# A change to a kernel

A Trainium2 kernel in raw Bass. Each change is traced through the code before it is run; then its result is given, and at the end why.

## The inputs

From the reference program:

~~~python
kernel_name = 'mk_adaln_d1_jaxref_r8_2fb051'
~~~

The reference program's inputs, by name, type and shape:

~~~text
L0_attn_x: float32 [4, 1024, 128]
L0_attn_Wq: float32 [128, 128]
L0_attn_bq: float32 [128]
L0_attn_Wk: float32 [128, 128]
L0_attn_bk: float32 [128]
L0_attn_Wv: float32 [128, 128]
L0_attn_bv: float32 [128]
L0_attn_Wo: float32 [128, 128]
L0_attn_bo: float32 [128]
L0_ffn_wqkv: float32 [2, 128, 1536]
L0_ffn_q_scale: float32 [2, 64]
L0_ffn_k_scale: float32 [2, 64]
L0_ffn_wo: float32 [2, 512, 128]
L0_ffn_ln_g: float32 [2, 128]
L0_ffn_ln_b: float32 [2, 128]
L0_ffn_w1: float32 [2, 128, 682]
L0_ffn_b1: float32 [2, 682]
L0_ffn_w2: float32 [2, 341, 128]
L0_ffn_b2: float32 [2, 128]
L0_c: float32 [4, 128]
L0_wmod: float32 [128, 768]
~~~

## The kernel

This version passes the check below. Parts that the changes do not touch are left out, as marked.

~~~python
from contextlib import ExitStack
from itertools import chain
import numpy as np
import concourse.bass as bass
from concourse import mybir
F32 = mybir.dt.float32
BF16 = mybir.dt.bfloat16
ALU = mybir.AluOpType
ACT = mybir.ActivationFunctionType
AX = mybir.AxisListType
P = 128
B, N, D = 4, 1024, 128
H, HD = 16, 8
TOK = B * N
CH = 512
NCH = TOK // CH
TPC = CH // P
TPB = N // P
GH = 4
NG = H // GH
PAIRS = H // 2
# ... lines 22 to 27 stand in the diff
VW = 2 * HD
ATT_SCALE = float(1.0 / np.sqrt(np.float32(HD)))
EPS = 1e-5
LH, LD = 8, 64
INNER = LH * LD
WINDOW = 64
HID = 341
HCH = ((0, 128), (128, 128), (256, HID - 256))
DEPTH = 2
TILES = DEPTH * B * TPB
CHUNKS = DEPTH * NCH
LAYER = TILES // DEPTH
V_RING = 5
QK_SCALE = 8.0
ROOT_HALF = float(np.sqrt(0.5))
# ... lines 43 to 65 stand in the diff
    after(sp, t["inverse_saved"], 16 * b)
    rows = t["head_rows"].rearrange("j (h k d) n -> k (j h) d n", h=GH, k=4)
    sp.dma_start(t["den"][:, :], rows[1, :, 0, b * N:(b + 1) * N].rearrange("g (a n) -> g a n", n=P)
                 ).then_inc(t["den_loaded"], 16)
    sp.dma_start(t["xa"][:, b, 1:N + 1], rows[0, :, :, b * N:(b + 1) * N]).then_inc(t["heads_loaded"], 16)
def save_inverse(sp, t, b):
    sp.wait_ge(t["inverse_ready"], b + 1)
    sp.dma_start(t["inverse_rows"][b].rearrange("h (a n) -> (h a) n", n=P), t["inverse"][:, :]
                 ).then_inc(t["inverse_saved"], 16)
def spread_inverse(sp, t, b):
    sp.wait_ge(t["inverse_saved"], 16 * b + 16)
    after(sp, t["context_ready"], b)
    src = t["inverse_rows"][b].rearrange("h (a n) -> h a n", a=1).broadcast_to((H, HD, N))
    sp.dma_start(t["inverse_all"][:, :], src).then_inc(t["inverse_loaded"], 16)
def guess_inverse(nc, act, t, b):
    act.wait_ge(t["den_loaded"], 16 * b + 16)
    after(act, t["inverse_saved"], 16 * b)
    nc.scalar.activation(t["inverse"][:, :], t["den"][:, :], ACT.Ln).then_inc(t["den_logged"], 1)
    act.wait_ge(t["den_logged"], b + 1)
    nc.scalar.activation(t["inverse"][:, :], t["inverse"][:, :], ACT.Exp, scale=-1.0).then_inc(t["den_guessed"], 1)
def refine_inverse(nc, pool, t, b):
    pool.wait_ge(t["den_guessed"], b + 1)
    den, inverse = t["den"][:, :], t["inverse"][:, :]
    nc.gpsimd.tensor_tensor(den, den, inverse, ALU.mult).then_inc(t["den_step"], 1)
    pool.wait_ge(t["den_step"], 2 * b + 1)
    nc.gpsimd.tensor_scalar(den, den, -1.0, 2.0, ALU.mult, ALU.add).then_inc(t["den_step"], 1)
    pool.wait_ge(t["den_step"], 2 * b + 2)
    nc.gpsimd.tensor_tensor(inverse, inverse, den, ALU.mult).then_inc(t["inverse_ready"], 1)
def divide_context(nc, pool, t, b):
    pool.wait_ge(t["heads_loaded"], 16 * b + 16)
    pool.wait_ge(t["inverse_loaded"], 16 * b + 16)
    heads = t["xa"][:, b, 1:N + 1]
    nc.gpsimd.tensor_tensor(heads, heads, t["inverse_all"][:, :], ALU.mult).then_inc(t["context_ready"], 1)
def store_last(sp, t):
    sp.wait_ge(t["out_kept"], 2 * NG * B + 1)
    sp.dma_start(t["head_rows"][NG - 1, :, (B - 1) * N + CH:B * N], t["head_out"][:, 1, :]
                 ).then_inc(t["out_placed"][1], OUT_INC)
def prep_phase(nc, t, dram):
    with ExitStack() as ctx:
        def sb(name, shape, dt=F32):
# ... lines 106 to 112 stand in the diff
        silu_c = sb("silu_c", [P, B])
        c_exp = sb("c_exp", [P, B])
        c_den = sb("c_den", [P, B])
        c_rec = sb("c_rec", [P, B])
        gate_sign = sb("gate_sign", [P, 2, B])
        gate_neg = sb("gate_neg", [P, 2, B])
        gate_abs = sb("gate_abs", [P, 2, B])
        banks = [ctx.enter_context(nc.psum_tensor(f"prep{i}", [P, CH], F32)) for i in range(8)]
        bank_q, bank_cv, bank_k, bank_x, bank_var = banks[0:2], banks[2:4], banks[4:6], banks[6], banks[7]
        ps_mod = bank_q[0]
        identity_loaded = sem("identity_loaded")
# ... lines 124 to 130 stand in the diff
        c_exp_ready = sem("c_exp_ready")
        mod_ready = sem("mod_ready")
        mod_step = sem("mod_step")
        bias_ready = sem("bias_ready")
        x_turned = sem("x_turned")
        x_kept = sem("x_kept")
        centred = sem("centred")
        squared = sem("squared")
        var_ready = sem("var_ready")
        log_ready = sem("log_ready")
        rstd_ready = sem("rstd_ready")
        normed_ready = sem("normed_ready")
        h_ready = sem("h_ready")
        qk_ready = sem("qk_ready")
        v_ready = sem("v_ready")
        high_ready = sem("high_ready")
        rest_ready = sem("rest_ready")
        mid_ready = sem("mid_ready")
        low_ready = t["low_ready"]
        v_kept = sem("v_kept")
        x_dram = dram["L0_attn_x"].rearrange("b (t p) d -> p (b t) d", p=P)
        c_consts = [(t["c_t"][:, :], dram["L0_c"].rearrange("b d -> d b")), (t["wmod"][:, :], dram["L0_wmod"])]
        consts = [
            (t["wv"][:, :], dram["L0_attn_Wv"]),
            (t["wq"][:, :], dram["L0_attn_Wq"]),
            (t["wk"][:, :], dram["L0_attn_Wk"]),
            (t["wo"][:, :], dram["L0_attn_Wo"]),
        ] + [(t["bias4"][:, i:i + 1], dram[f"L0_attn_{n}"].rearrange("(p a) -> p a", a=1))
             for i, n in enumerate(("bq", "bk", "bv", "bo"))]
        def columns(m):
# ... lines 161 to 168 stand in the diff
            for dst, src in c_consts:
                sp.dma_start(dst, src, allow_slow_non_contiguous=True).then_inc(c_loaded, 16)
            load_x(1)
            for dst, src in consts:
# ... lines 173 to 185 stand in the diff
            nc.gpsimd.memset(t["eps_col"][:, :], EPS).then_inc(consts_set, 1)
            nc.gpsimd.memset(t["k_stack"][:, :, :], 1.0).then_inc(k_clear, 1)
            for m in range(NCH):
                for w in range(2):
                    mid, low = t["qk_parts"][:, w, 1, columns(m)], t["qk_parts"][:, w, 2, columns(m)]
                    pool.wait_ge(mid_ready, 2 * m + w + 1)
                    nc.gpsimd.tensor_tensor(low, rest[:, m % 2, w], mid, ALU.subtract).then_inc(low_ready, 1)
        def prepare_act(act):
            def square(m):
                act.wait_ge(centred, m + 1)
                after(act, normed_ready, m - 1)
                nc.scalar.activation(rstd[:, m % 2], bank_cv[m % 2][:, :], ACT.Square).then_inc(squared, 1)
            def root(m):
                act.wait_ge(var_ready, m + 1)
                nc.scalar.activation(rstd[:, m % 2], bank_var[:, :], ACT.Ln, bias=t["eps_col"][:, :]
                                     ).then_inc(log_ready, 1)
                act.wait_ge(log_ready, m + 1)
                nc.scalar.activation(rstd[:, m % 2], rstd[:, m % 2], ACT.Exp, scale=-0.5).then_inc(rstd_ready, 1)
            def keep_high(m):
                for w, bank in enumerate((bank_q[m % 2], bank_k[m % 2])):
                    act.wait_ge(qk_ready, 2 * m + w + 1)
                    nc.scalar.activation(t["qk_parts"][:, w, 0, columns(m)], bank[:, :], ACT.Identity,
                                         bias=t["bias4"][:, w:w + 1]).then_inc(high_ready, 1)
            def keep_mid(m):
                for w in range(2):
                    act.wait_ge(rest_ready, 2 * m + w + 1)
                    nc.scalar.activation(t["qk_parts"][:, w, 1, columns(m)], rest[:, m % 2, w], ACT.Copy
                                         ).then_inc(mid_ready, 1)
# ... lines 214 to 228 left out
        def prepare_dve(dve):
# ... lines 230 to 237 left out
            def gates():
# ... lines 239 to 246 left out
                for n, s in enumerate((2, 5)):
# ... lines 248 to 252 left out
                for n, s in enumerate((2, 5)):
# ... lines 254 to 256 left out
                for n, s in enumerate((2, 5)):
# ... lines 258 to 263 left out
            def keep_x(m):
                dve.wait_ge(x_turned, m + 1)
                nc.vector.tensor_copy(t["x_t"][:, columns(m)], bank_x[:, :]).then_inc(x_kept, 1)
# ... lines 267 to 276 left out
            def keep_v(m):
                dve.wait_ge(v_ready, m + 1)
                nc.vector.tensor_copy(t["v_all"][:, m * TPC:(m + 1) * TPC, :],
                                      bank_cv[m % 2][:, :].rearrange("p (t f) -> p t f", t=TPC)).then_inc(v_kept, 1)
            def remainders(m):
                for w, bank in enumerate((bank_q[m % 2], bank_k[m % 2])):
                    dve.wait_ge(high_ready, 2 * m + w + 1)
                    after(dve, low_ready, 2 * (m - 2) + w + 1)
                    nc.vector.scalar_tensor_tensor(out=rest[:, m % 2, w], in0=bank[:, :],
                                                   scalar=t["bias4"][:, w:w + 1],
                                                   in1=t["qk_parts"][:, w, 0, columns(m)],
                                                   op0=ALU.add, op1=ALU.subtract).then_inc(rest_ready, 1)
            keep_x(0)
            modulation()
            keep_x(1)
            dve.wait_ge(const_loaded, 16 * len(consts))
            gates()
            nc.vector.tensor_copy(t["identity_bf"][:, :], t["identity"][:, :])
            modulate(0)
            keep_x(2)
            for m in range(NCH):
                keep_v(m)
                if m + 1 < NCH:
                    modulate(m + 1)
                remainders(m)
                if m + 3 < NCH:
# ... lines 303 to 312 stand in the diff
                after(pe, v_kept, m - 1)
                nc.tensor.matmul(bank_cv[m % 2][:, :], t["center"][:, :], t["x_t"][:, columns(m)],
                                 start=True, stop=True).then_inc(centred, 1)
            def variance(m):
                pe.wait_ge(squared, m + 1)
                after(pe, log_ready, m)
                nc.tensor.matmul(bank_var[:, :], t["mean"][:, :], rstd[:, m % 2], start=True, stop=True
                                 ).then_inc(var_ready, 1)
            def project_v(m):
                pe.wait_ge(h_ready, m + 1)
                for k in range(TPC):
                    mm = nc.tensor.matmul(bank_cv[m % 2][:, k * P:(k + 1) * P], h_mod[:, m % 2, k * P:(k + 1) * P],
                                          t["wv"][:, :], start=True, stop=True)
                mm.then_inc(v_ready, 1)
            def project_q(m):
                after(pe, rest_ready, 2 * (m - 2) + 1)
                nc.tensor.matmul(bank_q[m % 2][:, :], t["wq"][:, :], h_mod[:, m % 2], start=True, stop=True
                                 ).then_inc(qk_ready, 1)
            def project_k(m):
                after(pe, rest_ready, 2 * (m - 2) + 2)
# ... lines 333 to 338 left out
            turn_x(1)
            pe.wait_ge(consts_set, 3)
            variance(0)
            centre(1)
            pe.wait_ge(silu_step, 3)
            pe.wait_ge(const_loaded, 16 * len(consts))
            for s in range(6):
                nc.tensor.matmul(ps_mod[:, s * B:(s + 1) * B], t["wmod"][:, s * D:(s + 1) * D], silu_c[:, :],
                                 start=True, stop=True)
            nc.tensor.matmul(ps_mod[:, 6 * B:6 * B + 1], t["wo"][:, :], t["bias4"][:, 2:3],
                             start=True, stop=True).then_inc(mod_ready, 1)
            turn_x(2)
            for m in range(NCH):
                project_v(m)
                if m + 1 < NCH:
                    variance(m + 1)
                project_q(m)
                project_k(m)
                if m + 2 < NCH:
                    centre(m + 2)
# ... lines 359 to 364 stand in the diff
    QT = CH // P
    BLOCKS = 2 * KT
    POS = QT * GH
    VALUES_AT = 2
    TURN = VALUES_AT + GH * 5
    SLOTS = KT * GH + 1
    LEAD = KT + 4
    LAG = 2
    RING = 4
    BANKS = 3
    ROWS_INC = 16 * GH
    HEADS = (0, 2, 1, 3)
    FIRST_AT = 6
    with ExitStack() as ctx:
        def sb(name, shape, dt=F32):
            return ctx.enter_context(nc.sbuf_tensor(name, shape, dt))
        def sem(name):
            return t["first_scope"].enter_context(nc.semaphore(name))
        probs = sb("probs", [P, RING, GH, CH])
        row_max, max_rest, zeros, max_parts, max_rows = (t[name] for name in (
# ... lines 385 to 391 left out
        ps_max = [ctx.enter_context(nc.psum_tensor(f"ps_max{i}", [P, 2, CH], F32)) for i in range(2)]
        ps_score = [ctx.enter_context(nc.psum_tensor(f"ps_score{i}", [P, CH], F32)) for i in range(BANKS)]
        ps_out = ctx.enter_context(nc.psum_tensor("ps_out", [P, CH], F32))
# ... lines 395 to 398 left out
        stacked = t["stacked"]
        v_placed = [sem(f"v_placed{j}") for j in range(NG)]
# ... lines 401 to 407 left out
        bank_read = sem("bank_read")
        values_done = sem("values_done")
        out_kept = sem("out_kept")
        bank_ready = sem("bank_ready")
# ... lines 412 to 414 left out
        def slot_at(n, i, final):
            c, at = n // KT, GH * (n % KT) + i
            return c, at + (at >= TURN and not (final and c))
# ... lines 418 to 421 left out
                return None
            return (g, 1) if n < KT else (g + 1, 0)
        LOADS = [(t["wqkv"][:, :, :], dram["L0_ffn_wqkv"].rearrange("l p n -> p l n")),
                 (t["wout"][:, :, :, :].rearrange("p l c n -> p (l c) n"),
                  dram["L0_ffn_wo"].rearrange("l (c p) n -> p (l c) n", p=P)),
                 (t["w1"][:, :, :], dram["L0_ffn_w1"].rearrange("l p n -> p l n")),
                 (rope[:, :, :, :, :].rearrange("p a t w d -> p (a t w d)"), dram["rope"]),
                 (masks_in[:, :], dram["masks"]),
                 (t["b2"][:, :], dram["L0_ffn_b2"].rearrange("l p -> p l")),
                 (t["ln_g"][:, :], dram["L0_ffn_ln_g"].rearrange("l p -> p l")),
                 (t["ln_b"][:, :], dram["L0_ffn_ln_b"].rearrange("l p -> p l"))]
        for c, (at, n) in enumerate(HCH):
            LOADS.append((t["w2"][0:n, :, c], dram["L0_ffn_w2"][:, at:at + n].rearrange("l p n -> p l n")))
            for k in range(2):
                LOADS.append((t["b1"][0:n, :, k, c],
                              dram["L0_ffn_b1"][:, HID * k + at:HID * k + at + n].rearrange("l p -> p l")))
        for w, name in enumerate(("L0_ffn_q_scale", "L0_ffn_k_scale")):
            src = dram[name].rearrange("(a l) d -> a l d", a=1)
            for swapped, to, at, n in ((0, 0, 0, LD), (1, 0, LD // 2, LD // 2), (1, LD // 2, 0, LD // 2)):
                LOADS.append((scales[:, w, swapped, :, to:to + n], src[:, :, at:at + n].broadcast_to((P, DEPTH, n))))
# ... lines 442 to 450 stand in the diff
                else:
                    sp.wait_ge(bank_read, used(g, 0, TURN) if c else used(g - 1, 1, TURN))
                for h in range(GH):
                    at, own = HALF * (h % 2) + SROWS, MROWS * TPC * h
                    sp.dma_start(t["q_stack"][at:at + MROWS, 2 * j + h // 2, c * CH:(c + 1) * CH],
                                 max_rows[own:own + MROWS * TPC, c, :]).then_inc(rows_placed[c], 16)
            def place_out(b, g, j, c):
                sp.wait_ge(out_kept, 2 * g + (c + 2))
                sp.dma_start(t["head_rows"][j, :, bass.ds(b * N + c * CH, CH)], head_out[:, c, :]
                             ).then_inc(out_placed[c], 16)
            place_rows(0, 0, 0)
            def batch(b, first=False, last=False):
                for j in range(NG):
                    g = NG * b + j
                    final = last and j == NG - 1
                    if not (first and j == 0):
                        place_out(*((b, g - 1, j - 1) if j else (b - 1, g - 1, NG - 1)), 1)
                    place_rows(g, j, 1)
                    if b and j == 1:
                        save_inverse(sp, t, b - 1)
                    if not final:
                        place_rows(g + 1, (j + 1) % NG, 0)
                    if b and j == 0:
                        load_heads(sp, t, b - 1)
                    if b and j == 1:
                        spread_inverse(sp, t, b - 1)
                    if first:
                        for dst, src in LOADS[7 * j:7 * j + 7]:
# ... lines 479 to 484 stand in the diff
            for b in range(1, B - 1):
                batch(b)
            batch(B - 1, last=True)
        def attend_pool(pool):
            prepare["pool"](pool)
            def place_v(b, j):
                nc.gpsimd.tensor_copy(
                    t["v_slots"][:, j, :, :, 0:HD],
                    t["v_all"][:, bass.ds(b * TPB, TPB), GH * HD * j:GH * HD * (j + 1)]
                    .rearrange("p t (h d) -> p t h d", h=GH)).then_inc(v_placed[j], 1)
            def negative_parts(g, c):
                step = 4 * (2 * g + c)
                pool.wait_ge(max_taken, 2 * POS * g + POS * (c + 1))
                high, mid, low = (max_parts[:, c, :, k, :] for k in range(MROWS))
                nc.gpsimd.tensor_tensor(high, zeros[:, :, :], row_max[:, c], ALU.subtract).then_inc(part_step, 1)
                pool.wait_ge(part_step, step + 1)
                nc.gpsimd.tensor_tensor(max_rest[:, c], row_max[:, c], high, ALU.add).then_inc(part_step, 1)
                pool.wait_ge(part_step, step + 2)
                nc.gpsimd.tensor_tensor(mid, zeros[:, :, :], max_rest[:, c], ALU.subtract).then_inc(part_step, 1)
                pool.wait_ge(part_step, step + 3)
# ... lines 505 to 507 left out
            def add_bias(b):
                x = t["x_t"][:, b * N:(b + 1) * N]
# ... lines 510 to 515 left out
            for j in range(NG):
# ... lines 517 to 519 left out
            def batch(b, last):
                for j in range(NG):
                    g = NG * b + j
# ... lines 523 to 528 left out
                    if not (last and j == NG - 1):
                        for c in range(2):
                            negative_parts(g + 1, c)
                    if b == 1 and j == 0:
# ... lines 533 to 535 left out
                        for l in range(DEPTH):
                            for part in range(2):
                                for w in range(2):
                                    nc.gpsimd.tensor_tensor(
                                        t["table"][:, l, part, :, w, :], rope[:, part, :, w, :],
                                        scales[:, w, part, l:l + 1, :].broadcast_to((P, TPB, LD)), ALU.mult
# ... lines 542 to 548 left out
        def attend_act(act):
# ... lines 550 to 562 left out
            def batch(b, first=False, last=False):
                for j in range(NG):
                    g = NG * b + j
                    final = last and j == NG - 1
                    for n in range(BLOCKS):
# ... lines 568 to 580 left out
                        for i, h in enumerate(HEADS):
                            rows = turned(n, i, g, final)
                            if rows is not None:
                                keep_rows(*rows, used(g, n // KT, TURN))
# ... lines 585 to 588 left out
                            if i == 1 and n % KT == LAG - 1 and not (first and j == 0 and n < KT):
                                keep_out(g if n >= KT else g - 1, 0 if n >= KT else 1)
            keep_rows(0, 0, 1)
            batch(0, first=True)
# ... lines 593 to 595 left out
            keep_out(NG * B - 1, 1)
        def attend_dve(dve):
# ... lines 598 to 601 left out
            def first_pass(g):
                for c in range(2):
                    for k in range(POS):
                        q, pair, par = tile_at(k)
                        h = 2 * pair + par
# ... lines 607 to 612 left out
            def batch(b, last):
                for j in range(NG):
                    g = NG * b + j
                    if not (last and j == NG - 1):
# ... lines 617 to 629 left out
        def attend_pe(pe):
            prepare["pe"](pe)
            def first_pass(g, j, b, begin, end, first=False):
                for c in range(2):
                    for k in range(POS):
                        if not begin <= KT * c + k // 2 < end:
                            continue
                        if not first or c or k >= 2:
                            pe.wait_ge(max_taken, 2 * POS * g + (POS * c + k - 1))
                        if not c and not k:
                            pe.wait_ge(stacked[j], FILL_INC * b + FILL_INC)
                        q, pair, par = tile_at(k)
                        q += c * QT
                        rows = slice(HALF * par, HALF * par + SROWS)
                        for half in range(2):
                            if half:
                                yield
                            mm = nc.tensor.matmul(ps_max[k % 2][:, half, :],
                                                  t["q_stack"][rows, 2 * j + pair, q * P:(q + 1) * P],
                                                  t["k_stack"][rows, 2 * j + pair, half * CH:(half + 1) * CH],
                                                  start=True, stop=True)
                        mm.then_inc(max_scores, 1)
# ... lines 652 to 659 left out
            def scores(g, j, n, i, final, first):
                h = HEADS[i]
                pair, par = h // 2, h % 2
                c, slot = slot_at(n, i, final)
                if not first or c or slot >= 2:
                    pe.wait_ge(bank_read, used(g, c, slot - BANKS))
                rows = slice(HALF * par, HALF * par + HROWS)
                k = n % KT
                nc.tensor.matmul(ps_score[slot % BANKS][:, :],
                                 t["k_stack"][rows, 2 * j + pair, k * P:(k + 1) * P],
                                 t["q_stack"][rows, 2 * j + pair, c * CH:(c + 1) * CH],
                                 start=True, stop=True).then_inc(bank_ready, 1)
            def values(g, j, n, half, final=False):
                c, k = divmod(n, KT)
                cols = slice(half * CH // 2, (half + 1) * CH // 2)
# ... lines 675 to 678 left out
                for h in range(GH):
                    mm = nc.tensor.matmul(ps_out[32 * h:32 * h + VW, cols], t["v_slots"][:, j, k, h, :],
                                          probs[:, n % RING, h, cols], start=(k == 0 and half == 0),
                                          stop=(k == KT - 1 and half == 1))
                if half:
                    mm.then_inc(values_done, 1)
            def batch(b, first=False, last=False):
                for j in range(NG):
                    g = NG * b + j
                    final = last and j == NG - 1
                    ahead = first_pass(g, j, b, LEAD, BLOCKS)
                    if not final:
                        ahead = chain(ahead, first_pass(g + 1, (j + 1) % NG, b + (j + 1) // NG, 0, LEAD))
                    pe.wait_ge(v_placed[j], b + 1)
                    def weigh(n, half):
                        if n >= LAG:
                            values(g, j, n - LAG, half, final)
                        elif not (first and j == 0):
                            values(g - 1, (j - 1) % NG, BLOCKS + n - LAG, half)
                    for n in range(BLOCKS):
# ... lines 699 to 701 left out
                        for i in range(GH):
                            rows = turned(n, i, g, final)
                            if rows is not None:
                                turn_rows(*rows, used(g, n // KT, TURN - BANKS))
# ... lines 706 to 709 left out
                            scores(g, j, n, i, final, first and j == 0)
# ... lines 711 to 713 left out
                        if final and n == FIRST_AT:
                            pe.wait_ge(max_taken, 2 * POS * NG * B)
# ... lines 716 to 728 left out
            for _ in first_pass(0, 0, 0, 0, KT + 2, first=True):
# ... lines 730 to 733 left out
            batch(0, first=True)
# ... lines 735 to 737 left out
            for n in range(BLOCKS - LAG, BLOCKS):
                for half in range(2):
                    values(NG * B - 1, NG - 1, n, half, True)
        return {"sp": attend_sp, "pool": attend_pool, "act": attend_act, "dve": attend_dve, "pe": attend_pe}
def after(engine, sem, count):
    if not (isinstance(count, int) and count <= 0):
        engine.wait_ge(sem, count)
def transformer_phase(nc, t, out, attend):
    with ExitStack() as ctx:
        def sb(name, shape, dt=F32):
            return ctx.enter_context(nc.sbuf_tensor(name, shape, dt))
        def sem(name):
            return ctx.enter_context(nc.semaphore(f"layer_{name}"))
# ... lines 751 to 763 left out
        k_t = sb("k_t", [P, 4, WINDOW + N])
# ... lines 765 to 767 left out
        probs = sb("f_probs", [P, 2, LH, P])
# ... lines 769 to 780 left out
        in_sq, in_rstd = t["xb"][:, 3, 1:CH + 1], t["xb"][:, 3, CH + 1:N + 1]
        ps_qk = ctx.enter_context(nc.psum_tensor("ps_qk", [P, 2 * INNER], F32))
        ps_turn = ctx.enter_context(nc.psum_tensor("ps_turn", [P, 2 * INNER], F32))
        ps_sim = ctx.enter_context(nc.psum_tensor("ps_sim", [P, 2, 512], F32))
# ... lines 785 to 821 left out
        mid_ready = sem("mid_ready")
# ... lines 823 to 854 left out
        def chunk(s, offset):
            c, late = divmod(s - offset, TPC)
            return c if late == 0 and 0 <= c < CHUNKS else None
        def early(s, offset):
            c, late = divmod(s - offset, TPC)
            return c if late == 0 and 0 < c < NCH else None
        def place(c):
            l, rest = divmod(c, NCH)
            b, par = divmod(rest, 2)
            return l, b, par, 1 + par * CH
        def layer_buffers(l):
            return (t["xa"], t["xb"]) if l == 0 else (t["xb"], t["xa"])
        def own_rows(n):
            return shifted[:, (n // TPC) % 2, (n % TPC) * P:(n % TPC + 1) * P]
# ... lines 869 to 871 left out
        rows = unit[:, 0, :].rearrange("p (i n) -> p i n", i=2)
# ... lines 873 to 875 left out
        def _(sp):
            def shift(c):
                l, b, par, at = place(c)
                src = layer_buffers(l)[0]
# ... lines 880 to 883 left out
                after(sp, qk_done, TPC * (c - 1))
                after(sp, v_done, TPC * (c - 1))
                for lo in (0, 64):
                    first = par * CH + (lo == 0)
                    sp.dma_start(shifted[lo:lo + 64, c % 2, :], src[lo:lo + 64, b, first:first + CH]
                                 ).then_inc(shift_ready[c % 2], 16)
            def mix_values(n):
# ... lines 891 to 894 left out
                for dst, src in ((v_mix[0:64, ahead], v_aug[64:P, i]), (v_mix[64:P, i], v_aug[0:64, i])):
                    sp.dma_start(dst, src).then_inc(v_mixed[n % 2], 16)
# ... lines 897 to 909 left out
            for m in range(NCH):
                sp.wait_ge(o_kept, m + 1)
                sp.dma_start(out_v[:, m * TPC:(m + 1) * TPC, :], rows[:, m % 2].rearrange("p (t d) -> p t d", d=D)
# ... lines 913 to 916 left out
        def _(pe):
            def project_v(n):
                if n % TPC == 0:
                    c = n // TPC
# ... lines 921 to 928 left out
            def project_qk(n):
                if n % TPC == 0:
                    c = n // TPC
                    pe.wait_ge(shift_ready[c % 2], 32 * (c // 2 + 1))
                after(pe, unit_ready, n)
                for w in range(2):
                    mm = nc.tensor.matmul(ps_qk[:, w * INNER:(w + 1) * INNER], own_rows(n),
                                          wqkv[:, n // LAYER, w * INNER:(w + 1) * INNER], start=True, stop=True)
                mm.then_inc(qk_done, 1)
            def turn_qk(n):
# ... lines 939 to 941 left out
                if n < 23:
                    after(pe, in_logged, min((n + 10) // TPC, NCH))
# ... lines 944 to 946 left out
                for k in range(8):
                    mm = nc.tensor.transpose(ps_turn[:, k * P:(k + 1) * P], turned[:, n % 2, k * P:(k + 1) * P],
                                             t["identity"][:, :])
                mm.then_inc(turn_done, 1)
            def similarity(n):
# ... lines 952 to 957 left out
                for win in range(2):
                    for bank in range(2):
                        at = slice(64 * bank, 64 * bank + 64)
                        mask = masks[at, 1 if i == 0 and win == 0 else 0, :]
                        nc.tensor.matmul(ps_sim[64 * win:64 * win + 64, bank, :], t["identity_bf"][at, at],
                                         mask.rearrange("p (a k) -> p a k", a=1).broadcast_to((64, 4, P)),
                                         start=True, stop=False, skip_group_check=True)
                for h in range(LH):
                    at = slice(64 * (h % 2), 64 * (h % 2) + 64)
                    for win in range(2):
                        first = P * i + WINDOW * win
                        mm = nc.tensor.matmul(ps_sim[64 * win:64 * win + 64, h % 2, (h // 2) * P:(h // 2 + 1) * P],
                                              q_t[at, n % 2, h // 2, 64 * win:64 * win + 64],
                                              k_t[at, h // 2, first:first + P],
                                              start=False, stop=True, skip_group_check=True)
                mm.then_inc(sim_done, 1)
            def turn_probs(n):
# ... lines 975 to 977 left out
                if n >= TILES - 3:
                    after(pe, in_logged, min((n + 11) // TPC, NCH))
# ... lines 980 to 982 left out
                for h in range(LH):
                    mm = nc.tensor.transpose(ps_turn[:, h * P:(h + 1) * P], probs[:, n % 2, h, :],
                                             t["identity"][:, :])
                mm.then_inc(probs_turned, 1)
            def weigh_values(n):
# ... lines 988 to 994 left out
                for h in range(LH):
# ... lines 996 to 998 left out
                    mm = nc.tensor.matmul(out[64:P], probs_t[:, n % 2, h, 64:P], v_aug[:, i, h, :],
                                          start=True, stop=True)
                mm.then_inc(values_done, 1)
            def turn_heads(n):
# ... lines 1003 to 1008 left out
                for k in range(4):
                    mm = nc.tensor.transpose(ps_o[:, k * P:(k + 1) * P], heads[:, n % 2, k * P:(k + 1) * P],
                                             t["identity"][:, :])
                mm.then_inc(heads_turned, 1)
            def project_out(c):
                l = place(c)[0]
                pe.wait_ge(heads_kept, TPC * c + TPC)
                after(pe, hidden_ready[0], c)
                if c < 5:
# ... lines 1018 to 1023 left out
                    after(pe, mid_ready, c)
                for k in range(4):
                    mm = nc.tensor.matmul(ps_out, wout[:, l, k, :], heads_t[:, k, :],
                                          start=(k == 0), stop=(k == 3))
                mm.then_inc(out_projected, 1)
            def centre(c):
                pe.wait_ge(mid_ready, c + 1)
                after(pe, mid_ready, c + 1)
# ... lines 1032 to 1044 left out
            def gate0(c):
                at, width = HCH[0]
                pe.wait_ge(mid_h_ready, c + 1)
                after(pe, mid_normed, c + 1)
                nc.tensor.matmul(ps_gate[0][0:width, :], w1[:, place(c)[0], HID + at:HID + at + width], mid_h[:, :],
                                 start=True, stop=True).then_inc(gate_done[0], 1)
            def gate1(c):
                at, width = HCH[1]
# ... lines 1053 to 1055 left out
                nc.tensor.matmul(ps_gate[1][0:width, :], w1[:, place(c)[0], HID + at:HID + at + width], mid_h[:, :],
                                 start=True, stop=True).then_inc(gate_done[1], 1)
            def gate2(c):
                at, width = HCH[2]
                pe.wait_ge(mid_h_ready, c + 1)
                after(pe, gate_kept[1], c + 1)
                nc.tensor.matmul(ps_gate[2][0:width, :], w1[:, place(c)[0], HID + at:HID + at + width], mid_h[:, :],
                                 start=True, stop=True).then_inc(gate_done[2], 1)
            def linear0(c):
                at, width = HCH[0]
                pe.wait_ge(mid_h_ready, c + 1)
                after(pe, gate_kept[2], c + 1)
                nc.tensor.matmul(ps_linear[0][0:width, :], w1[:, place(c)[0], at:at + width], mid_h[:, :],
                                 start=True, stop=True).then_inc(linear_done[0], 1)
            def linear1(c):
                at, width = HCH[1]
# ... lines 1072 to 1079 left out
                nc.tensor.matmul(ps_linear[1][0:width, :], w1[:, place(c)[0], at:at + width], mid_h[:, :],
                                 start=True, stop=True).then_inc(linear_done[1], 1)
            def linear2(c):
                at, width = HCH[2]
                pe.wait_ge(mid_h_ready, c + 1)
                after(pe, hidden_ready[1], c + 1)
                nc.tensor.matmul(ps_linear[2][0:width, :], w1[:, place(c)[0], at:at + width], mid_h[:, :],
                                 start=True, stop=True).then_inc(linear_done[2], 1)
            def project_down(c):
# ... lines 1089 to 1091 left out
                for k, (at, width) in enumerate(HCH):
                    mm = nc.tensor.matmul(ps_down, w2[0:width, place(c)[0], k, :], hidden[0:width, k, :],
                                          start=(k == 0), stop=(k == 2))
                mm.then_inc(down_done, 1)
            def turn_rows(m):
# ... lines 1097 to 1100 left out
                for k in range(TPC):
                    mm = nc.tensor.transpose(ps_rows[:, m % 2, k * P:(k + 1) * P], totals[:, m % 2, k * P:(k + 1) * P],
                                             t["identity"][:, :])
                mm.then_inc(o_turned, 1)
# ... lines 1105 to 1115 left out
            def centre_in(c):
                pe.wait_ge(x_updated, c + 1)
                after(pe, hidden_ready[0], c - 3)
                if c < 4:
# ... lines 1120 to 1125 left out
                    after(pe, mid_ready, c - 3)
                nc.tensor.matmul(ps_in, t["center"][:, :], t["x_t"][:, c * CH:(c + 1) * CH], start=True, stop=True
                                 ).then_inc(in_centred, 1)
            def variance_in(c):
                pe.wait_ge(in_squared, c + 1)
                after(pe, probs_kept, TPC * c - 7)
                if c < 2:
                    after(pe, in_logged, c)
                    after(pe, q_kept, TPC * c - 6)
# ... lines 1135 to 1138 left out
            pe.wait_ge(t["out_kept"], 2 * NG * B + 1)
# ... lines 1140 to 1184 left out
        def _(act):
# ... lines 1186 to 1222 left out
            def keep_heads(n):
                act.wait_ge(heads_turned, n + 1)
                if n == 0:
                    for c in range(2):
                        act.wait_ge(t["out_placed"][c], OUT_INC * NG * B + 1)
                after(act, out_projected, n // TPC)
                nc.scalar.activation(heads_t[:, :, (n % TPC) * P:(n % TPC + 1) * P],
# ... lines 1230 to 1250 left out
            def keep_gate(c, k):
                l, (at, width) = place(c)[0], HCH[k]
# ... lines 1253 to 1266 left out
            def keep_rows(m):
# ... lines 1268 to 1271 left out
                nc.scalar.activation(rows[:, m % 2], ps_rows[:, m % 2], ACT.Copy).then_inc(o_kept, 1)
# ... lines 1273 to 1328 left out
        def _(dve):
# ... lines 1330 to 1379 left out
            def add_out(c):
                l, b, par, at = place(c)
                x_in = layer_buffers(l)[0]
                dve.wait_ge(out_projected, c + 1)
                nc.vector.tensor_tensor(x_mid[0:64, par, 0:CH], ps_out[0:64, :], x_in[0:64, b, at:at + CH], ALU.add)
                nc.vector.tensor_tensor(x_mid[64:P, par, 1:CH + 1], ps_out[64:P, :], x_in[64:P, b, at:at + CH],
                                        ALU.add).then_inc(mid_ready, 1)
                if par == 0:
                    dve.wait_ge(mid_ready, c + 1)
# ... lines 1389 to 1399 left out
            def gated_hidden(c, k):
                l, (at, width) = place(c)[0], HCH[k]
# ... lines 1402 to 1406 left out
            def add_down(c):
                l, b, par, at = place(c)
                x_res = layer_buffers(l)[1]
                dve.wait_ge(down_done, c + 1)
                for lo, first in ((0, 0), (64, 1)):
                    op = nc.vector.scalar_tensor_tensor(
                        out=x_res[lo:lo + 64, b, at:at + CH], in0=ps_down[lo:lo + 64, :],
                        scalar=b2[lo:lo + 64, l:l + 1], in1=x_mid[lo:lo + 64, par, first:first + CH],
# ... lines 1415 to 1430 left out
            def modulate_in(c):
                b, at = c // 2, 1 + (c % 2) * CH
# ... lines 1433 to 1435 left out
                nc.vector.tensor_scalar(t["xa"][:, b, at:at + CH], ps_in, t["mod"][:, 4, b:b + 1],
                                        t["mod"][:, 3, b:b + 1], ALU.mult, ALU.add).then_inc(input_ready, 1)
            attend["dve"](dve)
            dve.wait_ge(t["out_kept"], 2 * NG * B + 1)
# ... lines 1440 to 1484 left out
        def _(pool):
            def rope(n):
                i, l = n % TPB, n // LAYER
                x = unit[:, n % 2, :].rearrange("p (w h d) -> p w h d", w=2, d=LD)
                cos, sin = (table[:, l, part, i].rearrange("p w (a d) -> p w a d", a=1) for part in range(2))
# ... lines 1490 to 1510 left out
def build(nc, dram, out):
    with ExitStack() as whole:
        t = {}
        def sb(name, shape, dt=F32, scope=whole):
            t[name] = scope.enter_context(nc.sbuf_tensor(name, shape, dt))
        sb("identity", [P, P])
        sb("identity_bf", [P, P], BF16)
        sb("center", [P, P])
        sb("mean", [P, P])
        sb("eps_col", [P, 1])
        sb("c_t", [P, B])
        sb("mod", [P, 6, B])
        sb("wo_bv", [P, 1])
        sb("ga_bias", [P, B])
        sb("bias4", [P, 4])
        sb("wo", [D, D])
        sb("x_t", [P, TOK])
        sb("wqkv", [D, DEPTH, 3 * INNER])
        sb("wout", [P, DEPTH, INNER // P, D])
        sb("w1", [D, DEPTH, 2 * HID])
        sb("w2", [P, DEPTH, 3, D])
        sb("b1", [P, DEPTH, 2, 3])
        sb("b2", [P, DEPTH])
        sb("ln_g", [P, DEPTH])
# ... lines 1535 to 1541 stand in the diff
            t[name] = whole.enter_context(nc.semaphore(name))
        for name in ("attn_projected", "x_updated", "in_centred", "in_squared", "in_var_ready", "in_logged",
                     "in_rstd_ready", "in_scaled", "input_ready"):
            t[name] = whole.enter_context(nc.semaphore(name))
        t["out_placed"] = [whole.enter_context(nc.semaphore(f"out_placed{c}")) for c in range(2)]
        t["inverse_rows"] = nc.dram_tensor("inverse_rows", (B, H, N), F32, kind="Internal").ap()
        t["head_rows"] = nc.dram_tensor("head_rows", (NG, P, TOK), F32, kind="Internal").ap()
        with ExitStack() as first:
            t["first_scope"] = whole
            sb("wmod", [D, 6 * D], scope=first)
            sb("wq", [D, D], scope=first)
            sb("wk", [D, D], scope=first)
            sb("wv", [D, D], scope=first)
            sb("v_all", [P, B * TPB, D], scope=first)
            sb("q_stack", [P, PAIRS, N], BF16, scope=first)
            sb("k_stack", [P, PAIRS, N], BF16, scope=first)
            t["low_ready"] = whole.enter_context(nc.semaphore("low_ready"))
            t["parts_saved"] = [whole.enter_context(nc.semaphore(f"parts_saved{b}")) for b in range(B)]
            t["stacked"] = [whole.enter_context(nc.semaphore(f"stacked{j}")) for j in range(NG)]
            sb("v_slots", [P, NG, TPB, GH, VW], scope=first)
            sb("row_max", [P, 2, GH, TPC], scope=first)
            sb("max_rest", [P, 2, GH, TPC], scope=first)
            sb("zeros", [P, GH, TPC], scope=first)
            sb("max_parts", [P, 2, GH, MROWS, TPC], BF16, scope=first)
            sb("max_rows", [TURNED, 2, P], BF16, scope=first)
            with ExitStack() as parts:
                sb("qk_parts", [P, 2, 3, TOK], BF16, scope=parts)
                prepare = prep_phase(nc, t, dram)
            sb("inverse_all", [P, N], scope=first)
            sb("den", [P, P], scope=first)
            sb("inverse", [P, P], scope=first)
            attend = attention_phase(nc, t, dram, prepare)
        with ExitStack() as second:
            sb("xb", [P, B, N + 1], scope=second)
            t["inverse_all"] = t["xb"][:, 2, 1:N + 1]
            transformer_phase(nc, t, out, attend)
def shape_constants():
# ... lines 1579 to 1581 left out
    tok = np.arange(N, dtype=np.float32)
    freqs = np.tile(tok[:, None] * inv_freq[None, :], (1, 2)).astype(np.float64)
    base = ((half + np.float32(0.4 * LD)) / np.float32(1.4 * LD)).astype(np.float64)
    power = ((tok - N // 2) / np.float32(WINDOW // 2)).astype(np.float64)
    scale = np.tile(base[None, :] ** power[:, None], (1, 2))
    sign = np.where(np.arange(LD) < LD // 2, -1.0, 1.0)
    rope = np.empty((N, 2, 2, LD), np.float64)
    for w, s in enumerate((scale, 1.0 / scale)):
# ... lines 1590 to 1593 left out
    own, before = np.where(b <= a, 0.0, -1e30), np.where(b >= a, 0.0, -1e30)
    masks = np.stack([np.concatenate([before, own], 1), np.concatenate([np.full_like(before, -1e30), own], 1)], 1)
    masks = np.concatenate([masks, masks], 0).astype(np.float32)
    return {"identity": eye, "center": eye - np.float32(1.0 / D),
# ... lines 1598 to 1601 left out
def kernel(**inputs):
# ... lines 1603 to 1607 left out
    dram = {name: nc.dram_tensor(f"in_{name}_dram", a.shape, mybir.dt.from_np(a.dtype), kind="ExternalInput").ap()
            for name, a in arrays.items()}
    out = nc.dram_tensor("out_0_dram", (B, N, D), F32, kind="ExternalOutput").ap()
# ... lines 1611 to 1613 left out
~~~

## The check

Each version is built for the chip and then run in the instruction-level simulator with its race detector on. The run must end, and the outputs must be finite and agree with the reference within bounds. A version can fail by a data race, a semaphore race, a deadlock, NaN or inf, wrong values, a read of memory that it has not written, or a refusal by the build. The simulator fills memory that was never written with NaN and refuses most reads of bytes that still belong to an earlier tile.

## Change 1, to the kernel above

~~~diff
--- before.py
+++ after.py
@@ -22,6 +22,7 @@
 QROWS = (0, 1, 2, 0, 1, 0)
 KROWS = (0, 0, 0, 1, 1, 2)
 SROWS = HD * len(QROWS)
+X_RING = 3
 MROWS = 3
 HROWS = SROWS + MROWS
 HALF = P // 2
@@ -43,23 +44,32 @@
 NORM_SHIFT = 16
 TABLE_SET = "natural_log_exp_and_others"
 GELU_SET = "gelu_and_others"
-SAVE_INC = 16 * 2 * len(QROWS)
-FILL_INC = 16 * 4
+PARTS = 3
+SAVE_INC = 16 * (PARTS + len(KROWS))
+Q_RUNS = ((0, 3), (3, 2), (5, 1))
+FILL_INC = 16 * 2 * (len(Q_RUNS) + 1)
 TURNED = GH * MROWS * TPC
 OUT_INC = 16
 def fill_stack(sp, t, b, j):
-    for w, name in enumerate(("q_stack", "k_stack")):
-        for par in range(2):
-            src = t["part_rows"][w, :, :, :, bass.ds(b * N, N)].rearrange(
-                "(p a) r d n -> a p (r d) n", a=2)[par, 2 * j:2 * j + 2].rearrange("p r n -> r p n")
-            dst = t[name][HALF * par:HALF * par + SROWS, 2 * j:2 * j + 2, :]
-            sp.dma_start(dst, src).then_inc(t["stacked"][j], 16)
+    for par in range(2):
+        q_heads, k_heads = (t[name][:, :, :, bass.ds(b * N, N)].rearrange(
+            "(p a) r d n -> a p (r d) n", a=2)[par, 2 * j:2 * j + 2].rearrange("p r n -> r p n")
+            for name in ("q_rows", "k_rows"))
+        for at, parts in Q_RUNS:
+            first = HALF * par + HD * at
+            sp.dma_start(t["q_stack"][first:first + HD * parts, 2 * j:2 * j + 2, :], q_heads[0:HD * parts]
+                         ).then_inc(t["stacked"][j], 16)
+        sp.dma_start(t["k_stack"][HALF * par:HALF * par + SROWS, 2 * j:2 * j + 2, :], k_heads
+                     ).then_inc(t["stacked"][j], 16)
 def save_parts(sp, t, b):
-    sp.wait_ge(t["low_ready"], 4 * b + 4)
-    for w, rows in enumerate((QROWS, KROWS)):
-        for r, part in enumerate(rows):
-            sp.dma_start(t["part_rows"][w, :, r, :, bass.ds(b * N, N)],
-                         t["qk_parts"][:, w, part, bass.ds(b * N, N)]).then_inc(t["parts_saved"][b], 16)
+    cols = bass.ds(b * N, N)
+    for part, name in enumerate(("high_ready", "mid_ready", "low_ready")):
+        sp.wait_ge(t[name], 4 * b + 4)
+        sp.dma_start(t["q_rows"][:, part, :, cols], t["qk_parts"][:, 0, part, cols]).then_inc(t["parts_saved"][b], 16)
+        for r in range(len(KROWS)):
+            if KROWS[r] == part:
+                sp.dma_start(t["k_rows"][:, r, :, cols], t["qk_parts"][:, 1, part, cols]
+                             ).then_inc(t["parts_saved"][b], 16)
 def load_heads(sp, t, b):
     for c in range(2):
         sp.wait_ge(t["out_placed"][c], OUT_INC * NG * (b + 1) + 1)
@@ -106,7 +116,7 @@
             return ctx.enter_context(nc.sbuf_tensor(name, shape, dt))
         def sem(name):
             return t["first_scope"].enter_context(nc.semaphore(name))
-        x_tok = sb("x_tok", [P, 2, TPC, D])
+        x_tok = sb("x_tok", [P, X_RING, TPC, D])
         rstd = sb("a_rstd", [P, 2, CH])
         h_mod = sb("a_h_mod", [P, 2, CH])
         rest = sb("a_rest", [P, 2, 2, CH])
@@ -124,7 +134,7 @@
         center_loaded = sem("center_loaded")
         c_loaded = sem("c_loaded")
         const_loaded = sem("const_loaded")
-        x_loaded = [sem(f"x_loaded{i}") for i in range(2)]
+        x_loaded = [sem(f"x_loaded{i}") for i in range(X_RING)]
         consts_set = sem("consts_set")
         k_clear = sem("k_clear")
         silu_step = sem("silu_step")
@@ -161,8 +171,9 @@
             return slice(m * CH, (m + 1) * CH)
         def prepare_sp(sp):
             def load_x(m):
-                after(sp, x_turned, m - 1)
-                sp.dma_start(x_tok[:, m % 2], x_dram[:, m * TPC:(m + 1) * TPC, :]).then_inc(x_loaded[m % 2], 16)
+                after(sp, x_turned, m + 1 - X_RING)
+                sp.dma_start(x_tok[:, m % X_RING], x_dram[:, m * TPC:(m + 1) * TPC, :]
+                             ).then_inc(x_loaded[m % X_RING], 16)
             sp.dma_start(t["identity"][:, :], dram["identity"]).then_inc(identity_loaded, 16)
             load_x(0)
             sp.dma_start(t["center"][:, :], dram["center"]).then_inc(center_loaded, 16)
@@ -173,13 +184,13 @@
                 sp.dma_start(dst, src, allow_slow_non_contiguous=True).then_inc(const_loaded, 16)
             for m in range(2, NCH):
                 load_x(m)
-            for b in range(2):
-                save_parts(sp, t, b)
+            save_parts(sp, t, 0)
             sp.wait_ge(t["parts_saved"][0], SAVE_INC)
             sp.wait_ge(k_clear, 1)
-            for j in range(NG):
-                fill_stack(sp, t, 0, j)
-            save_parts(sp, t, 2)
+            fill_stack(sp, t, 0, 0)
+            for b in range(1, B):
+                save_parts(sp, t, b)
+                fill_stack(sp, t, 0, b)
         def prepare_pool(pool):
             nc.gpsimd.memset(t["mean"][:, :], 1.0 / D).then_inc(consts_set, 1)
             nc.gpsimd.memset(t["v_slots"][:, :, :, :, HD:VW], 1.0).then_inc(consts_set, 1)
@@ -303,10 +314,10 @@
                     keep_x(m + 3)
         def prepare_pe(pe):
             def turn_x(m):
-                pe.wait_ge(x_loaded[m % 2], 16 * (m // 2 + 1))
+                pe.wait_ge(x_loaded[m % X_RING], 16 * (m // X_RING + 1))
                 after(pe, x_kept, m)
                 for k in range(TPC):
-                    mm = nc.tensor.transpose(bank_x[:, k * P:(k + 1) * P], x_tok[:, m % 2, k, :], t["identity"][:, :])
+                    mm = nc.tensor.transpose(bank_x[:, k * P:(k + 1) * P], x_tok[:, m % X_RING, k, :], t["identity"][:, :])
                 mm.then_inc(x_turned, 1)
             def centre(m):
                 pe.wait_ge(x_kept, m + 1)
@@ -359,6 +370,7 @@
                 if m + 3 < NCH:
                     turn_x(m + 3)
         t["v_kept"], t["rest_ready"], t["bias_ready"] = v_kept, rest_ready, bias_ready
+        t["high_ready"], t["mid_ready"] = high_ready, mid_ready
         return {"sp": prepare_sp, "pool": prepare_pool, "act": prepare_act, "dve": prepare_dve, "pe": prepare_pe}
 def attention_phase(nc, t, dram, prepare):
     KT = N // P
@@ -442,9 +454,6 @@
         assert len(LOADS) <= 7 * NG
         def attend_sp(sp):
             prepare["sp"](sp)
-            save_parts(sp, t, B - 1)
-            for b in range(B):
-                sp.wait_ge(t["parts_saved"][b], SAVE_INC)
             def place_rows(g, j, c):
                 if isinstance(g, int) and (g, c) == (0, 0):
                     sp.wait_ge(bank_read, 1)
@@ -479,6 +488,7 @@
                             sp.dma_start(dst, src, allow_slow_non_contiguous=True).then_inc(loaded, 16)
                     place_out(b, g, j, 0)
                     if not last:
+                        sp.wait_ge(t["parts_saved"][b + 1], SAVE_INC)
                         sp.wait_ge(bank_ready, used(g, 1, SLOTS - 1))
                         fill_stack(sp, t, b + 1, j)
             batch(0, first=True)
@@ -1535,7 +1545,8 @@
         sb("ln_b", [P, DEPTH])
         sb("table", [P, DEPTH, 2, TPB, 2, LD])
         sb("masks", [P, 2, P], BF16)
-        t["part_rows"] = nc.dram_tensor("part_rows", (2, H, len(QROWS), HD, TOK), BF16, kind="Internal").ap()
+        t["q_rows"] = nc.dram_tensor("q_rows", (H, PARTS, HD, TOK), BF16, kind="Internal").ap()
+        t["k_rows"] = nc.dram_tensor("k_rows", (H, len(KROWS), HD, TOK), BF16, kind="Internal").ap()
         sb("xa", [P, B, N + 1])
         for name in ("den_loaded", "heads_loaded", "den_logged", "den_guessed", "den_step", "inverse_ready",
                      "inverse_saved", "inverse_loaded", "context_ready"):
~~~

### Trace

1. The hunks, in order.
- Constants: `X_RING = 3`, `PARTS = 3`, `SAVE_INC`, `Q_RUNS` and `FILL_INC`.
- `fill_stack`: q is read from `q_rows` in three runs per parity, k from `k_rows` in one DMA.
- `save_parts`: one q DMA per part and six k DMAs, behind `high_ready`, `mid_ready` and `low_ready`.
- `x_tok`, `x_loaded`, `load_x` and `turn_x`: ring of 2 becomes ring of 3.
- `prepare_sp`: save 0, fill (0,0), then save b and fill (0,b) for b = 1..3.
- `prep_phase`: exports two more semaphores.
- `attend_sp`: `save_parts(sp, t, B - 1)` and the loop of four `parts_saved` waits are removed.
- `batch` on SP: a wait on `parts_saved[b + 1]` before `fill_stack(b + 1, j)`.
- `build`: DRAM `part_rows` becomes `q_rows` (16,3,8,4096) and `k_rows` (16,6,8,4096).

2. Do the q runs rebuild `QROWS = (0, 1, 2, 0, 1, 0)`? Run (0,3) puts parts 0,1,2 at rows 0..23, run (3,2) puts parts 0,1 at 24..39, and run (5,1) puts part 0 at 40..47. `q_heads` has shape (24, 2, N) after the rearranges, and `q_heads[0:HD * parts]` takes 24, 16 and 8 rows. The destination slices match. For k, `KROWS[r] == part` writes r = 0,1,2 from part 0, r = 3,4 from part 1 and r = 5 from part 2, so all six slots of `k_rows` are written.

3. Counts. One fill issues 2 * (3 + 1) = 8 DMAs, 128 = `FILL_INC`; PE waits `FILL_INC * b + FILL_INC`. One save issues 3 + 6 = 9 DMAs, 144 = `SAVE_INC`. Both agree.

4. Are the parts written when saved? `keep_high` increments `high_ready` twice per chunk, so batch b has all its high values at 4b + 4; `mid_ready` and `low_ready` follow the same count. For b = 3 that is 16, the final value. The mid wait precedes the mid DMA and the low wait precedes the low one. Both names are placed in `t` before `attend_sp` calls the closure. No gap here.

5. x ring. `load_x(3)` waits `x_turned` >= 1, so chunk 0 has left slot 0; `load_x(7)` waits for 5, chunk 4 having left slot 1. `turn_x(7)` waits `x_loaded[1]` >= 48 after chunks 1, 4 and 7. A second load on one semaphore is issued only after the turn that consumed the first, so no two in-flight loads share one. The ring holds, and PE reaches each turn without needing a later load.

6. Space in bytes per partition. The outer scope is 77120: `x_t` 16384, `wqkv` 12288, `wout` 4096, `w1` 5456, `w2` 3072, `table` 16384, `xa` 16400, the rest 3040. The first scope is 62976: `wmod` 3072, three weights 1536, `v_all`, `q_stack` and `k_stack` 16384 each, `v_slots` 8192, the max buffers 1024. `qk_parts` is 49152. Prep is 6144 + 4096 + 4096 + 8192 + 160 = 22688. The sum is 211936. The Trainium skill's SBUF page gives about 208 KiB usable, so about 900 remain; rounding small tensors to 32 bytes adds 288. It fits narrowly.

7. DRAM order for the first fills. `fill_stack(0, j)` reads batch 0 columns only, and `sp.wait_ge(t["parts_saved"][0], SAVE_INC)` plus `k_clear` come first. For batches 1..3, `sp.wait_ge(t["parts_saved"][b + 1], SAVE_INC)` comes before each fill. The DRAM read-after-write is covered. The overwrite of the stacks still sits behind `bank_ready`.

8. Deadlock? SP waits in prep only on `x_turned`, the three part semaphores, `parts_saved[0]` and `k_clear`; the printed producers of these do not wait on attention work. PE waits on `stacked[j]` after its own prep. The chain has no cycle.

9. The removed loop had a second effect to check: who owns the bytes of `qk_parts` after its scope? `with ExitStack() as parts:` ends before `inverse_all`, `den`, `inverse` and the attention buffers are allocated. With stack allocation, `qk_parts` occupies 140096..189248. `inverse_all`, `den` and `inverse` take the first 5120, and `probs`, 4 * 4 * 512 * 4 = 32768 bytes, then lies inside the old `qk_parts` wherever the few other buffers fall. It spans several (w, part) planes of 8192 bytes, including batch 3's columns.

10. When is `probs` first written relative to the saves? ACT writes it from scores. A score needs the max rows in `q_stack`, placed by `place_rows(0, 0, 0)` on SP. In the old code that call came after `parts_saved[0..3]` had all reached `SAVE_INC`, so the chain SP, `rows_placed`, PE, `bank_ready`, ACT carried the completion of every read of `qk_parts`. `row_max`, `max_parts` and `max_rows`, which are written before that point, live in the first scope, outside the overlaid region; that fits the chain being the guard.

11. The new order: `save_parts(sp, t, 3)` issues nine DMAs, `fill_stack(0, 3)` issues eight, then `place_rows(0, 0, 0)` waits only for `bank_read` 1 and issues. The first printed wait on `parts_saved[1]` is at the end of batch 0, j = 0, after `place_out(b, g, j, 0)`, which itself waits for `out_kept`. By then ACT has filled `probs` for many blocks. `parts_saved[3]` is first awaited in batch 2.

12. Does something else order them? The low-part wait (16) orders the producers, not the DMA reads. The shared SP queue does not help: the Trainium skill's DMA page says completion is not FIFO per issuing engine, since DMAs use differing numbers of engines and only the full semaphore count shows completion. `stacked[3]` covers the fill DMAs, not the saves. `rows_placed` does not cover the saves of batches 1 to 3: SP issues its DMAs without having waited for them, and a row-placing DMA of 12 source partitions cannot use all 16 engines, which the saves use.

13. The ACT lines 550 to 562 and 568 to 580 and the PE lines 730 to 733 are left out; a wait on `parts_saved` could stand there. No printed line shows one, and the old SP loop made one unnecessary.

14. `den` and `inverse` look like another instance: as allocated in `build`, both overlay batch 2 columns of the high q part. `load_heads(sp, t, 0)` runs in batch 1, j = 0, after only `parts_saved[1]` has been awaited, so the reads counted by `parts_saved[2]` are unordered with that write as well. It comes later than the `probs` case.

15. Forecast: layout, counts, ring and space hold. The removed completion waits leave DMA reads of `qk_parts` for batches 1 to 3 unordered with ACT's writes to `probs` over the same bytes. First failure expected: a data race, with the reservation of the unseen ACT and PE lines.

Verdict before the run: it fails with a data race (chance of passing: 36 in 100).

### Result

The version failed with a data race.

~~~text
RaceCondition: Single-core race (core 0)
WRITE(probs) without proper synchronization with prior op READ(qk_parts) that updates parts_saved2 to 16, but this WRITE only waited on parts_saved2 >= 0. The prior op is SDMA packets on HWDGE queue of SP (qSPDynamicHW) engines 0,1,2,3,4,5,6,7,8,9,10,11,12,13,14,15 (#54 on engine 0).
Prior Instruction I-120 :  SP DMACopy wait:S[high_ready]>=12 out=[dt.bfloat16@q_rows_set+2048:[[98304, 16], [4096, 8], [1, 1024]]] in=[dt.bfloat16@qk_parts_set+2048:[[24576, 128], [1, 1], [1, 1024]]] queue=qSPDynamicHW mode=Copy oob_is_err=True cce_op=AluOpType.bypass single_packet=False ant_dge_precooked=False  update:S[parts_saved2]+=16
Current Instruction I-13126 : ACT Activation wait:S[bank_ready]>=2 out=[dt.float32@probs_set:[[8192, 128], [1, 512]]] in=[dt.float32@ps_score0_set:[[512, 128], [1, 512]], 0, 0.3535533845424652, 0] func=ActivationFunctionType.Exp  update:S[bank_read]++1
~~~

## Trying a fix

Step 11 found it: `I-120`, with `high_ready` >= 12, is batch 2's first save; ACT's `I-13126` writes `probs` having waited for `parts_saved2` >= 0. Restoring full-count waits before `place_rows(0, 0, 0)` also covers batches 1 and 3.

~~~diff
--- before.py
+++ after.py
@@ -455,4 +455,6 @@
         def attend_sp(sp):
             prepare["sp"](sp)
+            for b in range(1, B):
+                sp.wait_ge(t["parts_saved"][b], SAVE_INC)
             def place_rows(g, j, c):
                 if isinstance(g, int) and (g, c) == (0, 0):
~~~

SP reaches `place_rows(0, 0, 0)` only after every save has counted 144, so the old chain from the placed rows to ACT's first `probs` write again carries those reads. Batch 0 was already awaited in `prepare_sp`. All nine DMAs per batch are issued before these waits, so no cycle appears; space and counts stay. The later waits become redundant. That the left-out PE lines wait for the rows is likely. A fault hidden behind this race is the remaining risk. Chance of passing: 87 in 100.

The patched version passed the check.

The run confirms that the three added waits remove the reported race and that space and counts hold; the patched version was not run on a chip. They cure the fault: SP places no rows until the saves have landed. The patch gives up the overlap of the saves of batches 1 to 3 with the attention work that needs the first placed rows, and leaves the wait on `parts_saved[b + 1]` redundant. Step 14's `den` and `inverse` needed no added wait, as the hindsight shows.

## Why change 1 failed

A compute engine's write over bytes that a DMA reads must be ordered after that read, by a wait on the DMA's full semaphore count or by something else that comes only after the read. Here ACT's write had neither, and the race detector reported it; the Trainium skill's DMA page says that a count below the full one does not show completion. Before the change, the loop of four waits on SP protected these bytes.

A chip is exposed too. A later descriptor's completion shows earlier reads finished only on its own engine and queue; the save uses 16 engines, and a row-placing DMA of 12 source partitions cannot use all 16. A late read would put Exp output into `q_rows`. Not run; timing may usually hide it.

The trace in hindsight. Steps 9 to 11 decided it, and they hold, as does step 12's conclusion. Step 12's clause that `stacked[3]` does not cover the saves is false for their reads: the k fills issued after the last save have 48 partitions and so use 16 engines of SP's queue, and on each engine a later packet's write comes after an earlier packet's read. PE asks for `stacked[3]` only in the first pass of j = 3, after the first `probs` write, so it could not order that write. The recounts hold as well: 128 and 144 for the increments, 211936 bytes plus 288 of rounding, 48 for `x_loaded[1]`. Step 13 left open whether an unseen ACT or PE line waits on `parts_saved`; the message settles that none ordered this write for `parts_saved2`. Step 14 is false where it calls the reads counted by `parts_saved[2]` unordered with the write of `den`, and that write goes to `xb`, not over the bytes of `qk_parts`. `load_heads(sp, t, 0)` first waits for `out_placed`, whose DMAs move 128 partitions on all 16 engines of SP's queue and were issued after the saves, so their full counts come after the saves' reads. Step 10 rested partly on left-out lines for the `rows_placed` wait; the passing run fits its reading.

To carry over. When DMA completion waits are moved later or removed, list every later writer of the source's bytes, buffers allocated over it after its scope closes included, and find what orders the first write there after the read, such as the read's full semaphore count, or later DMAs' full counts on every engine of the queue that the read uses. A wait placed where the destination data is consumed may come too late.
